# A change to a kernel

A Trainium2 kernel in raw Bass. Each change is traced through the code before it is run; then its result is given, and at the end why.

## The inputs

From the reference program:

~~~python
kernel_name = 'mk_adj_resnorm_d4_adj_r2_82d9f9'
~~~

The reference program's inputs, by name, type and shape:

~~~text
x: float32 [4096, 64]
adj: float32 [4096, 4096]
L0_gnn_weight: float32 [64, 64]
L0_gnn_bias: float32 [64]
L1_gnn_W1: float32 [64, 64]
L1_gnn_wih1: float32 [192, 64]
L1_gnn_whh1: float32 [192, 64]
L1_gnn_bih1: float32 [192]
L1_gnn_bhh1: float32 [192]
L1_gnn_W2: float32 [64, 64]
L1_gnn_wih2: float32 [192, 64]
L1_gnn_whh2: float32 [192, 64]
L1_gnn_bih2: float32 [192]
L1_gnn_bhh2: float32 [192]
L2_gnn_W: float32 [64, 64]
L3_gnn_W: float32 [64, 128]
~~~

## The kernel

This version passes the check below. Lines that stand in the diff are not repeated here, as marked.

~~~python
from contextlib import ExitStack
import concourse.bass as bass
from concourse import mybir
N, D = 4096, 64
P = 128
JB = N // P
GC = 512
G = N // GC
B = GC // P
Q = G // 2
JP = JB // 2
NLOAD = 16
MAX_NEIGH = 100
STEP = 128
KEEP = 127 * STEP
CUT = KEEP - MAX_NEIGH * STEP
SCALE = 256.0
EPS = 1e-5
LAYERS = 5
EARLY = JB - 2 * B
ALU = mybir.AluOpType
ACT = mybir.ActivationFunctionType
AX = mybir.AxisListType.X
F32, F16, BF16 = mybir.dt.float32, mybir.dt.float16, mybir.dt.bfloat16
FP8, I16 = mybir.dt.float8e4, mybir.dt.int16
def build(nc, a):
    with ExitStack() as ctx:
        def sb(name, shape, dt=F32):
            return ctx.enter_context(nc.sbuf_tensor(name, shape, dt))
        def ps(name, shape):
            return ctx.enter_context(nc.psum_tensor(name, shape, F32))
        def sem(name):
            return ctx.enter_context(nc.semaphore(name))
        adjT = sb("adjT", [P, Q, JB, 2 * GC], FP8)
        xm = sb("xm", [P, N])
        xrow = sb("xrow", [P, JB, D])
        hrow = sb("hrow", [P, JB, D])
        S = [sb(f"S{i}", [P, JB, 2 * D], F16) for i in range(2)]
        wgt = sb("wgt", [P, 2, 2, GC], I16)
        yT = sb("yT", [P, 2, GC])
        rz = sb("rz", [P, B, 2 * D])
        nn = sb("nn", [P, B, D])
        t1 = sb("t1", [P, B, D])
        t2 = sb("t2", [P, B, D])
        ts = sb("ts", [P, B, D])
        z = sb("z", [P, B, D])
        zc = sb("zc", [P, B, D])
        sq = sb("sq", [P, B, D])
        stat = sb("stat", [P, 3, 2 * B])
        rstd = sb("rstd", [P, 2 * B])
        mhalf = sb("mhalf", [P, JB])
        ones = sb("ones", [P, GC], BF16)
        cutw = sb("cutw", [P, P], BF16)
        degsum = sb("degsum", [P, JB])
        deg1 = sb("deg1", [P, JB])
        rdeg = sb("rdeg", [P, JB])
        scaleb = sb("scaleb", [P, B])
        dinv = sb("dinv", [P, JB])
        dinvS = sb("dinvS", [P, JB])
        consts = sb("consts", [P, 3 * P])
        tri = sb("tri", [P, P], BF16)
        fix = sb("fix", [P, P], BF16)
        eye8 = sb("eye8", [P, P], FP8)
        w_y = sb("w_y", [P, 4 * D])
        w_g = sb("w_g", [P, 2, 4 * D])
        w_m = t1[:, :, :].rearrange("p b d -> p (b d)").rearrange("p (l c) -> p l c", l=2)
        brow = rz[0:2, :, :].rearrange("p b d -> p (b d)").rearrange("p (l c) -> p l c", l=2)
        b16 = sb("b16", [34, 2, 4 * D], F16)
        bias0 = sb("bias0", [P, D])
        identity = consts[:, 2 * P:3 * P]
        Y = [ps(f"Y{c}", [P, GC]) for c in range(2)]
        both = ps("both", [P, 2, B, 4 * D])
        gates = [both[:, c, :, :] for c in range(2)]
        V = [both[:, 1, 2 * c:2 * c + 2, :].rearrange("p b d -> p (b d)") for c in range(2)]
        turn = [ps(f"turn{c}", [P, GC]) for c in range(2)]
        def rowsum(odd, half):
            return gates[odd][:, 2 * half, :].rearrange("p (b d) -> p b d", d=D)
        wide = [hrow[:, 2 * B * i:2 * B * (i + 1), :] for i in range(3)]
        picked = [rz[:, :, :], hrow[:, 6 * B:8 * B, :].rearrange("p b d -> p (b d)").rearrange("p (b c) -> p b c", c=P)]
        load = [sem(f"load{i}") for i in range(NLOAD)]
        small_in = sem("small_in")
        gate_zero = sem("gate_zero")
        gate_in = sem("gate_in")
        gate_prod = sem("gate_prod")
        gate_const = sem("gate_const")
        x_in = [sem(f"x_in{g}") for g in range(G)]
        consts_in = sem("consts_in")
        const_ready = sem("const_ready")
        bias_added = sem("bias_added")
        v_done = [sem(f"v_done{c}") for c in range(2)]
        w_ready = [sem(f"w_ready{c}") for c in range(2)]
        v_total = [sem(f"v_total{c}") for c in range(2)]
        deg_picked = [sem(f"deg_picked{c}") for c in range(2)]
        deg_in = sem("deg_in")
        deg_step = sem("deg_step")
        dinv_pow = sem("dinv_pow")
        dinv_ready = sem("dinv_ready")
        y_done = sem("y_done")
        y_half = sem("y_half")
        y0_out = [sem(f"y0_out{c}") for c in range(2)]
        y_out = sem("y_out")
        combined = sem("combined")
        sums_read = sem("sums_read")
        rz_ready = sem("rz_ready")
        n_in = sem("n_in")
        n_ready = sem("n_ready")
        chain = sem("chain")
        var_ready = sem("var_ready")
        rstd_ready = sem("rstd_ready")
        rows0_ready = sem("rows0_ready")
        rows_ready = sem("rows_ready")
        turned = sem("turned")
        xT_ready = sem("xT_ready")
        hi_ready = sem("hi_ready")
# ... lines 115 to 120 stand in the diff
        SMALL = 16 * 9
        CONSTS = 9
        block = ctx.enter_context(nc.Block())
        @block.sync
        def _(sp):
            for g in range(G - 1, -1, -1):
                blk = slice(g * B, (g + 1) * B)
                sp.dma_start(xrow[:, blk, :], a["xrow"][:, blk, :]).then_inc(x_in[g], 16)
            sp.dma_start(bias0[:, :], a["bias"].to_broadcast([P, D])).then_inc(small_in, 16)
            for half in range(2):
                rows = slice(half * D, (half + 1) * D)
                sp.dma_start(w_y[rows, 0:D], a["L2W"]).then_inc(small_in, 16)
                sp.dma_start(w_y[rows, D:2 * D], a["L3WT"][D:2 * D, :]).then_inc(small_in, 16)
                sp.dma_start(w_y[rows, 2 * D:3 * D], a["L3WT"][0:D, :]).then_inc(small_in, 16)
                sp.dma_start(w_y[rows, 3 * D:4 * D], a["w0"]).then_inc(small_in, 16)
            for l in range(2):
                for half in range(2):
                    sp.dma_start(w_m[D:P, l, half * D:(half + 1) * D], a[f"W{l + 1}T"]).then_inc(gate_in, 16)
            sp.wait_ge(gate_zero, 3)
            for l in range(2):
                for src, b, rows, at in (("whh", "bhh", slice(0, D), 3 * D), ("wih", "bih", slice(D, P), 2 * D)):
                    w, row = a[f"{src}{l + 1}T"], 1 if b == "bhh" else 0
                    sp.dma_start(w_g[rows, l, 0:2 * D], w[:, 0:2 * D]).then_inc(gate_in, 16)
# ... lines 144 to 153 stand in the diff
                pool.wait_ge(var_ready, n + 1)
                nc.gpsimd.tensor_tensor(rstd[:, 0:blocks], stat[:, 2, 0:blocks], mhalf[:, 0:blocks], ALU.pow)\
                    .then_inc(rstd_ready, 1)
            def split_rows(layer, g):
                blk = slice(g * B, (g + 1) * B)
                pool.wait_ge(rows_ready, (layer - 1) * G + g + 1)
                scale = dinvS[:, blk] if layer == 2 else scaleb[:, 0:B]
                pool.wait_ge(s_ready, (layer + 1) * G + g)
                rows = hrow if layer == 1 else xrow
# ... lines 163 to 169 stand in the diff
                for n in range(JP):
                    i = q * JP + n
                    if i >= NLOAD:
                        pool.wait_ge(load[i % NLOAD], 16 * (i // NLOAD))
                    jp = JP - 1 - n
                    pool.dma_start(adjT[:, q, 2 * jp:2 * jp + 2, :], a["adjT"][q, jp]).then_inc(load[i % NLOAD], 16)
                    if i == 6:
                        pool.wait_ge(const_ready, CONSTS)
                        pool.wait_ge(small_in, SMALL)
# ... lines 179 to 186 stand in the diff
            for g in range(G):
# ... lines 188 to 200 stand in the diff
                if layer == 0:
                    if g >= 2:
                        act.wait_ge(combined, g - 1)
# ... lines 204 to 213 stand in the diff
                nc.scalar.activation(xm[rows, g * GC:(g + 1) * GC], turn[g % 2][rows, :], ACT.Copy).then_inc(xT_ready, 1)
            def hi_of_rows(layer, g):
                blk = slice(g * B, (g + 1) * B)
                hi = S[(layer + 1) % 2][:, blk, 0:D]
                if layer == 2:
                    act.wait_ge(t_ready, G + g + 1)
                    nc.scalar.activation(hi, ts[:, :, :], ACT.Copy).then_inc(hi_ready, 1)
                else:
# ... lines 222 to 231 stand in the diff
                        act.wait_ge(v_done[c], q * JB + t + 1)
                        nc.scalar.activation(wgt[:, c, t % 2, :], V[c][:, :], ACT.Relu).then_inc(w_ready[c], 1)
                take_y(0, 2 * q)
            def gate(layer, g):
                e = layer * G + g
                act.wait_ge(combined, e + 1)
                if e > G:
                    act.wait_ge(rows_ready, e - G)
                nc.scalar.activation(rz[:, :, :], gates[g % 2][:, :, 0:2 * D], ACT.Sigmoid).then_inc(rz_ready, 1)
                act.wait_ge(n_in, e - G + 1)
                nc.scalar.activation(nn[:, :, :], t2[:, :, :], ACT.Tanh).then_inc(n_ready, 1)
            for layer in range(1, LAYERS):
                if layer in TURNS:
                    take_xT(layer, 0)
# ... lines 246 to 257 stand in the diff
        @block.vector
        def _(dve):
            steps = [0]
            def did(ins):
                steps[0] += 1
                ins.then_inc(chain, 1)
            def after():
                dve.wait_ge(chain, steps[0])
            def norm(n, z, zc, sq, dst, ready):
                blocks = z.shape[1]
                after()
                did(nc.vector.tensor_reduce(stat[:, 0, 0:blocks], z, AX, ALU.add))
                after()
                did(nc.vector.scalar_tensor_tensor(out=zc, in0=stat[:, 0, 0:blocks, None].to_broadcast([P, blocks, D]),
                                                   scalar=-1.0 / D, in1=z, op0=ALU.mult, op1=ALU.add))
                after()
                did(nc.vector.tensor_tensor(sq, zc, zc, ALU.mult))
                after()
                did(nc.vector.tensor_reduce(stat[:, 1, 0:blocks], sq, AX, ALU.add))
                after()
                nc.vector.tensor_scalar(stat[:, 2, 0:blocks], stat[:, 1, 0:blocks], 1.0 / D, EPS, ALU.mult, ALU.add)\
                    .then_inc(var_ready, 1)
                dve.wait_ge(rstd_ready, n + 1)
                nc.vector.tensor_tensor(dst, zc, rstd[:, 0:blocks, None].to_broadcast([P, blocks, D]), ALU.mult)\
                    .then_inc(ready, 1)
            def take_y(layer, g):
                e = layer * G + g
                if layer == 0:
                    dve.wait_ge(y_done, e + 1)
                    if g >= 2:
                        dve.wait_ge(combined, g - 1)
                    nc.vector.tensor_copy(yT[:, 1, :], Y[1][:, :]).then_inc(y0_out[1], 1)
                else:
                    dve.wait_ge(y_half, e - G + 1)
                    nc.vector.tensor_tensor(xm[D:P, g * GC:(g + 1) * GC], Y[e % 2][D:P, :], yT[D:P, e % 2, :], ALU.add)\
                        .then_inc(y_out, 1)
            def rows0(q):
                pair = xrow[:, 2 * q * B:(2 * q + 2) * B, :]
                if q == 0:
                    dve.wait_ge(bias_added, 1)
                dve.wait_ge(combined, 2 * q + 2)
                did(nc.vector.tensor_tensor(wide[0].rearrange("p (c b) d -> p c (b d)", c=2), gates[0][:, 0:4:2, :],
                                            pair.rearrange("p (c b) d -> p c (b d)", c=2), ALU.add))
                norm(q, wide[0], wide[1], wide[2], pair, rows0_ready)
            def pick_degree(q, c):
                dve.wait_ge(v_total[c], q + 1)
                nc.vector.tensor_tensor(picked[c], V[c][:, :].rearrange("p (b c) -> p b c", c=P),
                                        identity[:, None, :].to_broadcast([P, B, P]), ALU.mult)\
                    .then_inc(deg_picked[c], 1)
            def sum_degree(q):
                for c in range(2):
                    e = 2 * q + c
                    dve.wait_ge(deg_picked[c], q + 1)
                    nc.vector.tensor_reduce(degsum[:, e * B:(e + 1) * B], picked[c], AX, ALU.add).then_inc(deg_in, 1)
            def split_rows0(q):
                blk = slice(2 * q * B, (2 * q + 2) * B)
                dve.wait_ge(rows0_ready, q + 1)
                did(nc.vector.tensor_scalar(S[1][:, blk, 0:D], xrow[:, blk, :], SCALE, None, ALU.mult))
# ... lines 316 to 337 stand in the diff
                                    ALU.mult).then_inc(const_ready, 1)
            dve.wait_ge(gate_in, 16 * 20)
            nc.vector.tensor_scalar(w_g[0:D, :, :], w_g[0:D, :, :], 1.0 / SCALE, None, ALU.mult).then_inc(gate_const, 1)
# ... lines 341 to 357 stand in the diff
                nc.vector.tensor_scalar(deg1[:, :], degsum[:, :], -1.0 / STEP, 1.0 - CUT / STEP, ALU.mult, ALU.add)\
                    .then_inc(deg_step, 1)
                dve.wait_ge(deg_step, 1)
                nc.vector.reciprocal(rdeg[:, :], deg1[:, :]).then_inc(dinv_ready, 1)
            def gated(layer, g, old):
                e = layer * G + g
                dve.wait_ge(rz_ready, e - G + 1)
                did(nc.vector.tensor_tensor(t1[:, :, :], rz[:, :, 0:D], gates[g % 2][:, :, 3 * D:4 * D], ALU.mult))
                after()
                nc.vector.tensor_tensor(t2[:, :, :], t1[:, :, :], gates[g % 2][:, :, 2 * D:3 * D], ALU.add).then_inc(n_in, 1)
                dve.wait_ge(n_ready, e - G + 1)
                did(nc.vector.tensor_tensor(t1[:, :, :], old, nn[:, :, :], ALU.subtract))
                after()
                did(nc.vector.tensor_tensor(t2[:, :, :], t1[:, :, :], rz[:, :, D:2 * D], ALU.mult))
                after()
                did(nc.vector.tensor_tensor(z[:, :, :], t2[:, :, :], nn[:, :, :], ALU.add))
                after()
            degrees()
            for layer in range(1, LAYERS):
                if layer == 2:
# ... lines 378 to 386 stand in the diff
                    if layer == 1:
                        gated(1, g, xrow[:, blk, :])
                        nc.vector.tensor_scalar(hrow[:, blk, :], z[:, :, :], 0.0, None, ALU.max).then_inc(rows_ready, 1)
                        if 1 <= g < G - 1:
                            take_y(1, g + 1)
                        continue
                    if layer == 2:
                        gated(2, g, hrow[:, blk, :])
                        did(nc.vector.scalar_tensor_tensor(out=z[:, :, :], in0=z[:, :, :], scalar=0.0,
                                                           in1=xrow[:, blk, :], op0=ALU.max, op1=ALU.add))
                        if 1 <= g < G - 1:
                            take_y(2, g + 1)
                    if layer == 3:
                        dve.wait_ge(combined, e + 1)
                        nc.vector.tensor_tensor(t2[:, :, :], rowsum(g % 2, 0),
                                                dinv[:, blk, None].to_broadcast([P, B, D]), ALU.mult).then_inc(sums_read, 1)
                        dve.wait_ge(sums_read, g + 1)
# ... lines 404 to 416 stand in the diff
                n = TURNS[layer] + g
                if n >= 2:
                    pe.wait_ge(xT_ready, n - 1)
                if g < 2:
                    pe.wait_ge(s_ready, layer * G + g + 1)
                for b in range(B):
                    s, to = S[layer % 2][:, g * B + b, :], slice(b * P, (b + 1) * P)
                    if layer == 4:
                        mm = nc.tensor.matmul(turn[g % 2][:, to], s, eye8[:, :], start=True, stop=True)
                    else:
                        nc.tensor.matmul(turn[g % 2][0:D, to], s[:, 0:D], eye8[:, :], start=True, stop=False)
                        mm = nc.tensor.matmul(turn[g % 2][0:D, to], s[:, D:2 * D], eye8[:, :], start=False, stop=True)
                mm.then_inc(turned, 1)
            def combine(layer, g):
                e = layer * G + g
                if layer == 0:
                    pe.wait_ge(y0_out[g % 2], g // 2 + 1)
                    if g >= 2:
                        pe.wait_ge(rows0_ready, g // 2)
# ... lines 436 to 442 stand in the diff
                    pe.wait_ge(deg_picked[0], Q)
                    pe.wait_ge(deg_picked[1], Q)
                elif layer in (1, 2):
                    pe.wait_ge(n_in, e - G - 1)
                elif layer == 3 and g < 2:
# ... lines 448 to 455 stand in the diff
                    if layer in (1, 2):
                        l, to = layer - 1, gates[g % 2][:, b, :]
                        nc.tensor.matmul(to, ones[0:34, 0:P], b16[:, l, :], start=True, stop=False)
                        mm = nc.tensor.matmul(to, xm[:, c0:c0 + P], w_g[:, l, :], start=False, stop=True)
                    if layer == 3:
                        mm = nc.tensor.matmul(rowsum(g % 2, 0)[:, b, :], y, w_y[:, 0:D], start=True, stop=True)
                    if layer == 4:
                        nc.tensor.matmul(rowsum(g % 2, 0)[:, b, :], y, w_y[:, D:2 * D], start=True, stop=True)
                        mm = nc.tensor.matmul(rowsum(g % 2, 1)[:, b, :], xm[:, c0:c0 + P], w_y[:, 2 * D:3 * D],
                                              start=True, stop=True)
                mm.then_inc(combined, 1)
            def weigh(q, t, c):
                if t == 0 and q >= 1:
                    pe.wait_ge(y0_out[c], q)
                jb = JB - 1 - t
                if q == 0 and t % B == 0:
                    pe.wait_ge(s_ready, t // B + 1)
                mm = nc.tensor.matmul(Y[c][:, :], S[0][:, jb, :], wgt[:, c, t % 2, :].bitcast(BF16),
# ... lines 474 to 480 stand in the diff
                    if t % 2 == 0:
                        i = q * JP + t // 2
                        pe.wait_ge(load[i % NLOAD], 16 * (i // NLOAD + 1))
                    for c in range(2):
                        if t == 0:
                            if q >= 1:
                                pe.wait_ge(deg_picked[c], q)
# ... lines 488 to 493 stand in the diff
                        nc.tensor.matmul(V[c][:, :], tri[:, :], adj_tile(q, jb, c), start=False, stop=False,
# ... lines 495 to 512 stand in the diff
                    weigh(q, JB - 1, c)
            def product(layer, g, first, last):
                if first == last:
                    return
                if first == 0:
                    if layer == 1 and g < 2:
# ... lines 519 to 528 stand in the diff
                        for b in range(B):
                            mm = nc.tensor.matmul(Y[g % 2][:, b * P:(b + 1) * P], S[1][:, g * B + b, :], eye8[:, :],
# ... lines 531 to 541 stand in the diff
                if layer == 1:
                    combine(0, G - 2)
                combine(layer - 1, G - 1)
                first_two(layer, c, t)
                if layer in TURNS:
                    transpose_features(layer, 0)
                    transpose_features(layer, 1)
# ... lines 549 to 565 stand in the diff
    import concourse.bacc as bacc
    from concourse.bass_utils import run_bass_kernel_spmd
    def flat(v):
        return np.ascontiguousarray(v)
    x, adj = np.asarray(x), np.asarray(adj)
    behind = np.tril(np.ones((P, P), np.float32), -1)
    eye = np.eye(P, dtype=np.float32)
    tri = KEEP * eye - STEP * behind
    arrays = {
        "adjT": flat(adj.reshape(Q, 2 * GC, JP, 2, P).transpose(0, 2, 4, 3, 1)).reshape(Q, JP, P, 4 * GC),
        "xrow": flat(x.reshape(JB, P, D).transpose(1, 0, 2)),
        "consts": flat(np.concatenate([tri, -STEP - tri, eye], axis=1)),
        "w0": flat(L0_gnn_weight), "bias": flat(np.asarray(L0_gnn_bias).reshape(1, D)),
        "W1T": flat(np.asarray(L1_gnn_W1).T), "W2T": flat(np.asarray(L1_gnn_W2).T),
        "wih1T": flat(np.asarray(L1_gnn_wih1).T), "wih2T": flat(np.asarray(L1_gnn_wih2).T),
        "whh1T": flat(np.asarray(L1_gnn_whh1).T), "whh2T": flat(np.asarray(L1_gnn_whh2).T),
        "bih1": flat(np.asarray(L1_gnn_bih1).reshape(1, 3 * D)), "bhh1": flat(np.asarray(L1_gnn_bhh1).reshape(1, 3 * D)),
        "bih2": flat(np.asarray(L1_gnn_bih2).reshape(1, 3 * D)), "bhh2": flat(np.asarray(L1_gnn_bhh2).reshape(1, 3 * D)),
        "L2W": flat(L2_gnn_W), "L3WT": flat(np.asarray(L3_gnn_W).T),
    }
# ... lines 586 to 593 stand in the diff
~~~

## The check

Each version is built for the chip and then run in the instruction-level simulator with its race detector on. The run must end, and the outputs must be finite and agree with the reference within bounds. A version can fail by a data race, a semaphore race, a deadlock, NaN or inf, wrong values, a read of memory that it has not written, or a refusal by the build. The simulator fills memory that was never written with NaN and refuses most reads of bytes that still belong to an earlier tile.

## Change 1, to the kernel above

~~~diff
--- before.py
+++ after.py
@@ -115,6 +115,8 @@
         t_ready = sem("t_ready")
         s_ready = sem("s_ready")
         stored = sem("stored")
+        UNITS = [[(g * B, B) for g in range(G)] for _ in range(LAYERS)]
+        UNITS[-1][-1:] = [(JB - B, B // 2), (JB - B // 2, B // 2)]
         def adj_tile(q, jb, c):
             return adjT[:, q, jb, c * GC:(c + 1) * GC]
         TURNS = {1: 0, 2: G, 4: 2 * G}
@@ -144,10 +146,10 @@
                     sp.dma_start(w_g[rows, l, at:at + D], w[:, 2 * D:3 * D]).then_inc(gate_in, 16)
                     sp.dma_start(brow[row:row + 1, l, 0:2 * D], a[f"{b}{l + 1}"][:, 0:2 * D]).then_inc(gate_in, 16)
                     sp.dma_start(brow[row:row + 1, l, at:at + D], a[f"{b}{l + 1}"][:, 2 * D:3 * D]).then_inc(gate_in, 16)
-            for g in range(G):
-                sp.wait_ge(rows_ready, 3 * G + g + 1)
-                sp.dma_start(a["out"][g], xrow[:, g * B:(g + 1) * B, :]).then_inc(stored, 16)
-            sp.wait_ge(stored, 16 * G)
+            for u, (b0, nb) in enumerate(UNITS[-1]):
+                sp.wait_ge(rows_ready, 3 * G + u + 1)
+                sp.dma_start(a["out"][:, b0:b0 + nb, :], xrow[:, b0:b0 + nb, :]).then_inc(stored, 16)
+            sp.wait_ge(stored, 16 * len(UNITS[-1]))
         @block.gpsimd
         def _(pool):
             def root(n, blocks):
@@ -163,7 +165,7 @@
                 nc.gpsimd.tensor_tensor(ts[:, :, :], rows[:, blk, :], scale[:, :, None].to_broadcast([P, B, D]), ALU.mult)\
                     .then_inc(t_ready, 1)
                 pool.wait_ge(t_ready, (layer - 1) * G + g + 1)
-                pool.wait_ge(hi_ready, layer * G + g + 1)
+                pool.wait_ge(hi_ready, (layer - 1) * G + g + 1)
                 s = S[(layer + 1) % 2][:, blk, :]
                 nc.gpsimd.tensor_tensor(s[:, :, D:2 * D], ts[:, :, :], s[:, :, 0:D], ALU.subtract).then_inc(s_ready, 1)
             for q in range(Q):
@@ -179,8 +181,9 @@
                         pool.wait_ge(s_ready, G)
                         nc.gpsimd.tensor_tensor(xrow[:, :, :], xrow[:, :, :],
                                                 bias0[:, None, :].to_broadcast([P, JB, D]), ALU.add).then_inc(bias_added, 1)
-                    if q >= 1 and n == 13:
-                        root(q - 1, 2 * B)
+                    if q >= 2 and n == 13:
+                        root(q - 2, 2 * B)
+            root(Q - 2, 2 * B)
             root(Q - 1, 2 * B)
             pool.wait_ge(deg_step, 1)
             nc.gpsimd.tensor_tensor(dinv[:, :], deg1[:, :], mhalf[:, :], ALU.pow).then_inc(dinv_pow, 1)
@@ -188,13 +191,14 @@
                 split_rows(1, g)
             pool.wait_ge(dinv_ready, 2)
             for layer in (2, 3, 4):
-                for g in range(G):
-                    root(Q + (layer - 2) * G + g, B)
+                for g, (_, nb) in enumerate(UNITS[layer]):
+                    root(Q + (layer - 2) * G + g, nb)
                     if layer < 4:
                         split_rows(layer, g)
         @block.scalar
         def _(act):
-            act.dma_start(consts[:, :], a["consts"]).then_inc(consts_in, 16)
+            act.dma_start(consts[:, 0:P], a["consts"][:, 0:P]).then_inc(consts_in, 16)
+            act.dma_start(consts[:, P:3 * P], a["consts"][:, P:3 * P]).then_inc(consts_in, 16)
             def take_y(layer, g):
                 e = layer * G + g
                 act.wait_ge(y_done, e + 1)
@@ -204,10 +208,11 @@
                     nc.scalar.activation(yT[:, 0, :], Y[0][:, :], ACT.Copy).then_inc(y0_out[0], 1)
                     return
                 act.wait_ge(combined, e - 1)
+                nb = UNITS[layer][g][1]
                 if layer in (1, 2):
                     nc.scalar.activation(yT[D:P, e % 2, :], Y[e % 2][0:D, :], ACT.Copy).then_inc(y_half, 1)
                 else:
-                    nc.scalar.activation(yT[:, e % 2, :], Y[e % 2][:, :], ACT.Copy).then_inc(y_out, 1)
+                    nc.scalar.activation(yT[:, e % 2, 0:nb * P], Y[e % 2][:, 0:nb * P], ACT.Copy).then_inc(y_out, 1)
             def take_xT(layer, g):
                 act.wait_ge(turned, TURNS[layer] + g + 1)
                 rows = slice(0, P if layer == 4 else D)
@@ -222,10 +227,6 @@
                     act.wait_ge(rows_ready, (layer - 1) * G + g + 1)
                     rows = hrow if layer == 1 else xrow
                     nc.scalar.activation(hi, rows[:, blk, :], ACT.Copy, scale=SCALE).then_inc(hi_ready, 1)
-            for g in range(G - 1, -1, -1):
-                blk = slice(g * B, (g + 1) * B)
-                act.wait_ge(x_in[g], 16)
-                nc.scalar.activation(S[0][:, blk, 0:D], xrow[:, blk, :], ACT.Copy, scale=SCALE).then_inc(hi_ready, 1)
             for q in range(Q):
                 for t in range(JB):
                     for c in range(2):
@@ -246,12 +247,12 @@
                     take_xT(layer, 1)
                 take_y(layer, 0)
                 take_y(layer, 1)
-                for g in range(G):
+                for g in range(len(UNITS[layer])):
                     if layer in (1, 2):
                         gate(layer, g)
-                    if 1 <= g < G - 1:
-                        if layer in TURNS:
-                            take_xT(layer, g + 1)
+                    if 1 <= g < G - 1 and layer in TURNS:
+                        take_xT(layer, g + 1)
+                    if 1 <= g < len(UNITS[layer]) - 1:
                         take_y(layer, g + 1)
                     if layer < 4:
                         hi_of_rows(layer, g)
@@ -316,22 +317,26 @@
                 after()
                 nc.vector.scalar_tensor_tensor(out=S[1][:, blk, D:2 * D], in0=xrow[:, blk, :], scalar=SCALE,
                                                in1=S[1][:, blk, 0:D], op0=ALU.mult, op1=ALU.subtract).then_inc(s_ready, 2)
-            nc.vector.memset(w_g[:, :, :], 0.0).then_inc(gate_zero, 1)
-            nc.vector.memset(brow[:, :, :], 0.0).then_inc(gate_zero, 1)
-            nc.vector.memset(b16[:, :, :], 0.0).then_inc(gate_zero, 1)
-            nc.vector.memset(mhalf[:, :], -0.5).then_inc(const_ready, 1)
-            nc.vector.memset(scaleb[:, :], SCALE).then_inc(const_ready, 1)
             nc.vector.memset(cutw[:, :], -float(CUT) / P).then_inc(const_ready, 1)
             nc.vector.memset(ones[:, :], 1.0).then_inc(const_ready, 1)
+            nc.vector.memset(brow[:, :, :], 0.0).then_inc(gate_zero, 1)
+            nc.vector.memset(w_g[:, :, :], 0.0).then_inc(gate_zero, 1)
             dve.wait_ge(consts_in, 16)
             nc.vector.tensor_copy(tri[:, :], consts[:, 0:P]).then_inc(const_ready, 1)
+            dve.wait_ge(consts_in, 32)
             nc.vector.tensor_copy(fix[:, :], consts[:, P:2 * P]).then_inc(const_ready, 1)
-            nc.vector.tensor_copy(eye8[:, :], consts[:, 2 * P:3 * P], saturate=False).then_inc(const_ready, 1)
             for g in range(G - 1, -1, -1):
                 blk = slice(g * B, (g + 1) * B)
-                dve.wait_ge(hi_ready, G - g)
+                dve.wait_ge(x_in[g], 16)
+                did(nc.vector.tensor_scalar(S[0][:, blk, 0:D], xrow[:, blk, :], SCALE, None, ALU.mult))
+                after()
                 nc.vector.scalar_tensor_tensor(out=S[0][:, blk, D:2 * D], in0=xrow[:, blk, :], scalar=SCALE,
                                                in1=S[0][:, blk, 0:D], op0=ALU.mult, op1=ALU.subtract).then_inc(s_ready, 1)
+                if g == G - 1:
+                    nc.vector.memset(b16[:, :, :], 0.0).then_inc(gate_zero, 1)
+                    nc.vector.memset(mhalf[:, :], -0.5).then_inc(const_ready, 1)
+                    nc.vector.memset(scaleb[:, :], SCALE).then_inc(const_ready, 1)
+                    nc.vector.tensor_copy(eye8[:, :], consts[:, 2 * P:3 * P], saturate=False).then_inc(const_ready, 1)
             dve.wait_ge(small_in, SMALL)
             nc.vector.tensor_scalar(w_y[:, 0:3 * D], w_y[:, 0:3 * D], 1.0 / SCALE, None, ALU.mult).then_inc(const_ready, 1)
             nc.vector.tensor_scalar(w_y[:, 3 * D:4 * D], w_y[:, 3 * D:4 * D], 2.0 ** (127 - MAX_NEIGH) / SCALE, None,
@@ -341,17 +346,24 @@
             nc.vector.tensor_copy(b16[0:2, :, :], brow[:, :, :]).then_inc(gate_const, 1)
             dve.wait_ge(gate_const, 2)
             nc.vector.tensor_tensor(b16[32:34, :, :], brow[:, :, :], b16[0:2, :, :], ALU.subtract).then_inc(gate_const, 1)
-            dve.wait_ge(gate_prod, 1)
-            nc.vector.tensor_scalar(w_g[D:P, :, :], gates[0][D:P, 0:4:2, :], 1.0 / SCALE, None, ALU.mult).then_inc(gate_const, 1)
-            dve.wait_ge(gate_const, 4)
+            dve.wait_ge(gate_const, 3)
             for q in range(Q):
+                if q == Q - 1:
+                    rows0(q - 1)
+                    split_rows0(q - 1)
                 pick_degree(q, 0)
                 pick_degree(q, 1)
                 take_y(0, 2 * q + 1)
+                if q == 0:
+                    dve.wait_ge(gate_prod, 2)
+                    nc.vector.tensor_scalar(w_g[D:P, :, :], gates[0][D:P, 0:4:2, :], 1.0 / SCALE, None, ALU.mult).then_inc(gate_const, 1)
                 if q < Q - 1:
                     sum_degree(q)
-                rows0(q)
-                split_rows0(q)
+                if 1 <= q < Q - 1:
+                    rows0(q - 1)
+                    split_rows0(q - 1)
+            rows0(Q - 1)
+            split_rows0(Q - 1)
             def degrees():
                 sum_degree(Q - 1)
                 dve.wait_ge(deg_in, G)
@@ -378,9 +390,9 @@
                     dve.wait_ge(dinv_pow, 1)
                     nc.vector.tensor_scalar(dinvS[:, :], dinv[:, :], SCALE, None, ALU.mult).then_inc(dinv_ready, 1)
                     dve.wait_ge(dinv_ready, 2)
-                for g in range(G):
+                for g, (b0, nb) in enumerate(UNITS[layer]):
                     e = layer * G + g
-                    blk = slice(g * B, (g + 1) * B)
+                    blk = slice(b0, b0 + nb)
                     if layer in (1, 2) and g == 0:
                         take_y(layer, 0)
                         take_y(layer, 1)
@@ -404,13 +416,13 @@
                         did(nc.vector.tensor_tensor(z[:, :, :], t2[:, :, :], xrow[:, blk, :], ALU.add))
                     if layer == 4:
                         dve.wait_ge(combined, e + 1)
-                        did(nc.vector.tensor_tensor(t2[:, :, :], rowsum(g % 2, 0),
-                                                    rdeg[:, blk, None].to_broadcast([P, B, D]), ALU.mult))
+                        did(nc.vector.tensor_tensor(t2[:, 0:nb, :], rowsum(g % 2, 0)[:, 0:nb, :],
+                                                    rdeg[:, blk, None].to_broadcast([P, nb, D]), ALU.mult))
                         after()
-                        nc.vector.tensor_tensor(t1[:, :, :], t2[:, :, :], rowsum(g % 2, 1), ALU.add).then_inc(sums_read, 1)
+                        nc.vector.tensor_tensor(t1[:, 0:nb, :], t2[:, 0:nb, :], rowsum(g % 2, 1)[:, 0:nb, :], ALU.add).then_inc(sums_read, 1)
                         dve.wait_ge(sums_read, G + g + 1)
-                        did(nc.vector.tensor_tensor(z[:, :, :], t1[:, :, :], xrow[:, blk, :], ALU.add))
-                    norm(Q + (layer - 2) * G + g, z[:, :, :], zc[:, :, :], sq[:, :, :], xrow[:, blk, :], rows_ready)
+                        did(nc.vector.tensor_tensor(z[:, 0:nb, :], t1[:, 0:nb, :], xrow[:, blk, :], ALU.add))
+                    norm(Q + (layer - 2) * G + g, z[:, 0:nb, :], zc[:, 0:nb, :], sq[:, 0:nb, :], xrow[:, blk, :], rows_ready)
         @block.tensor
         def _(pe):
             def transpose_features(layer, g):
@@ -436,7 +448,7 @@
                 else:
                     pe.wait_ge(y_out, e - G + 1)
                 if layer in (1, 2, 4):
-                    pe.wait_ge(xT_ready, TURNS[layer] + g + 1)
+                    pe.wait_ge(xT_ready, TURNS[layer] + min(g + 1, G))
                 if layer == 1 and g == 0:
                     pe.wait_ge(rows0_ready, Q)
                 elif layer == 1 and g == 1:
@@ -448,8 +460,9 @@
                     pe.wait_ge(n_in, 2 * G - 1 + g)
                 elif layer >= 3:
                     pe.wait_ge(sums_read, e - 3 * G - 1)
-                for b in range(B):
-                    c0 = g * GC + b * P
+                b0, nb = UNITS[layer][g]
+                for b in range(nb):
+                    c0 = (b0 + b) * P
                     y = yT[:, g % 2, b * P:(b + 1) * P]
                     if layer == 0:
                         mm = nc.tensor.matmul(rowsum(0, g % 2)[:, b, :], y, w_y[:, 3 * D:4 * D], start=True, stop=True)
@@ -474,7 +487,7 @@
                                       start=(t == 0), stop=(t == JB - 1), skip_group_check=True)
                 if t == JB - 1:
                     mm.then_inc(y_done, 1)
-            pe.wait_ge(const_ready, CONSTS - 2)
+            pe.wait_ge(const_ready, 3)
             for q in range(Q):
                 for t in range(JB):
                     jb = JB - 1 - t
@@ -488,6 +501,8 @@
                             nc.tensor.matmul(V[c][:, :], cutw[:, :], ones[:, :], start=True, stop=False,
                                              skip_group_check=True)
                         else:
+                            if q == 0 and t == 1:
+                                pe.wait_ge(const_ready, 4)
                             pe.wait_ge(w_ready[c], q * JB + t)
                             nc.tensor.matmul(V[c][:, :], fix[:, :], adj_tile(q, jb + 1, c), start=False, stop=False,
                                              skip_group_check=True)
@@ -495,18 +510,20 @@
                                          skip_group_check=True).then_inc(v_done[c], 1)
                         if t >= 1:
                             weigh(q, t - 1, c)
-                    if q == 0 and t == 16:
-                        pe.wait_ge(gate_in, 16 * 20)
-                        for l in range(2):
-                            mm = nc.tensor.matmul(gates[0][:, 2 * l, :], w_m[D:P, l, :], w_g[D:P, l, :], start=True, stop=True)
-                        mm.then_inc(gate_prod, 1)
-                    if q >= 1 and t == 3:
-                        if q == 1:
-                            pe.wait_ge(const_ready, CONSTS)
-                            pe.wait_ge(gate_const, 4)
+                    if q == Q - 1 and t == 3:
                         combine(0, 2 * q - 2)
                         combine(0, 2 * q - 1)
+                if q == 0:
+                    pe.wait_ge(gate_in, 16 * 20)
+                if q == 1:
+                    pe.wait_ge(const_ready, CONSTS)
+                    pe.wait_ge(gate_const, 4)
                 for c in range(2):
+                    if q == 0:
+                        mm = nc.tensor.matmul(gates[0][:, 2 * c, :], w_m[D:P, c, :], w_g[D:P, c, :], start=True, stop=True)
+                        mm.then_inc(gate_prod, 1)
+                    elif q < Q - 1:
+                        combine(0, 2 * q - 2 + c)
                     pe.wait_ge(w_ready[c], (q + 1) * JB)
                     nc.tensor.matmul(V[c][:, :], fix[:, :], adj_tile(q, 0, c), start=False, stop=True,
                                      skip_group_check=True).then_inc(v_total[c], 1)
@@ -519,10 +536,13 @@
                         pe.wait_ge(y0_out[g], Q)
                     else:
                         pe.wait_ge(y_out, (layer - 1) * G + g - 1)
+                b0, nb = UNITS[layer][g]
+                q, c0 = b0 // (2 * B), b0 % (2 * B) * P
+                cols = adjT[:, q, :, c0:c0 + nb * P]
                 for jb in range(first, last):
                     if g < 2 and jb % B == 0:
                         pe.wait_ge(s_ready, layer * G + jb // B + 1)
-                    mm = nc.tensor.matmul(Y[g % 2][:, :], S[layer % 2][:, jb, :], adj_tile(g // 2, jb, g % 2),
+                    mm = nc.tensor.matmul(Y[g % 2][:, 0:nb * P], S[layer % 2][:, jb, :], cols[:, jb, :],
                                           start=(jb == 0), stop=(jb == JB - 1), skip_group_check=True)
                 if last == JB:
                     if layer == 3:
@@ -531,11 +551,13 @@
                                                   start=False, stop=True, skip_group_check=True)
                     mm.then_inc(y_done, 1)
             def first_two(layer, a, b):
-                for g, lo, hi, at in ((0, 0, EARLY, 0), (1, 0, EARLY, EARLY), (0, EARLY, JB, 2 * EARLY),
-                                      (1, EARLY, JB, JB + EARLY)):
-                    x, y = max(a, at), min(b, at + hi - lo)
-                    if x < y:
-                        product(layer, g, lo + x - at, lo + y - at)
+                at = 0
+                for lo, hi in ((0, EARLY), (EARLY, JB - B), (JB - B, JB)):
+                    for g in range(2):
+                        x, y = max(a, at), min(b, at + hi - lo)
+                        if x < y:
+                            product(layer, g, lo + x - at, lo + y - at)
+                        at += hi - lo
             for layer in range(1, LAYERS):
                 c, t = {1: (7, 48), 2: (9, 50), 3: (9, 50), 4: (5, 50)}[layer]
                 first_two(layer, 0, c)
@@ -549,17 +571,21 @@
                 first_two(layer, t, 62)
                 combine(layer, 0)
                 first_two(layer, 62, 64)
-                for g in range(2, G):
+                for g in range(2, len(UNITS[layer])):
                     c, t = {1: (9, 14), 2: (9, 14), 3: (5, 14), 4: (5, 14)}[layer]
                     if g == 2:
-                        c, t = {1: (16, 20), 2: (12, 18), 3: (8, 26), 4: (8, 12)}[layer]
+                        c, t = {1: (16, 20), 2: (16, 18), 3: (8, 26), 4: (8, 12)}[layer]
+                    if g == 3 and layer == 2:
+                        c, t = 20, 22
+                    if g == G and layer == 4:
+                        c, t = 10, 10
                     product(layer, g, 0, c)
                     combine(layer, g - 1)
                     product(layer, g, c, t)
-                    if layer in TURNS:
+                    if layer in TURNS and g < G:
                         transpose_features(layer, g)
                     product(layer, g, t, JB)
-            combine(LAYERS - 1, G - 1)
+            combine(LAYERS - 1, len(UNITS[-1]) - 1)
 def kernel(x, adj, L0_gnn_weight, L0_gnn_bias, L1_gnn_W1, L1_gnn_wih1, L1_gnn_whh1, L1_gnn_bih1, L1_gnn_bhh1,
            L1_gnn_W2, L1_gnn_wih2, L1_gnn_whh2, L1_gnn_bih2, L1_gnn_bhh2, L2_gnn_W, L3_gnn_W):
     import numpy as np
@@ -586,8 +612,8 @@
     nc = bacc.Bacc("TRN2", target_bir_lowering=False, num_devices=1)
     aps = {n: nc.dram_tensor(f"in_{n}", v.shape, mybir.dt.from_np(v.dtype), kind="ExternalInput").ap()
            for n, v in arrays.items()}
-    aps["out"] = nc.dram_tensor("out_rows", (G, P, B * D), F32, kind="ExternalOutput").ap()
+    aps["out"] = nc.dram_tensor("out_rows", (P, JB, D), F32, kind="ExternalOutput").ap()
     build(nc, aps)
     r = run_bass_kernel_spmd(nc, [{f"in_{n}": v for n, v in arrays.items()}], core_ids=[0])
     rows = r.results[0]["out_rows"]
-    return flat(rows.reshape(G, P, B, D).transpose(0, 2, 1, 3)).reshape(N, D)
+    return flat(rows.reshape(P, JB, D).transpose(1, 0, 2)).reshape(N, D)
~~~

### Trace

1. Hunks in diff order.
- `UNITS` is defined: layers 0 to 3 have 8 units of 4 blocks, and layer 4 has 9, the last two being (28,2) and (30,2).
- SP: the stores follow the units, and `out` becomes (P, JB, D).
- Pool: the `hi_ready` threshold drops by G. Roots run one pair later. Layer 4 runs 9 roots.
- Scalar: the `consts` load becomes two DMAs, both incrementing `consts_in`. The layer-0 hi copies go. `take_y` is narrowed to `nb`.
- Vector: memsets are reordered and the hi copies are added. The `w_g[D:P]` step moves into q=0, and `rows0` is delayed.
- Tensor: the `const_ready` waits become 3 and then 4. The gate product moves to the end of q=0. Layer-0 combines move to the ends of q=1 and q=2. `first_two` is reordered, and products use `cols`.
- Host: the output reshape changes.

2. Is the output layout right? `rows.reshape(P, JB, D).transpose(1, 0, 2)` puts row jb*128+p in place. SP stores blocks 0-3, and so on to 28-29 and 30-31. `rows_ready` reaches 3*8+9 = 33, the last wait is 24+8+1 = 33, and `stored` totals 144. This is consistent.

3. Does `hi_ready` still match? The removed scalar loop gave 8 increments and the wait `rows_ready`-fed hi of layer 1 is now the first. The pool waits `(layer - 1) * G + g + 1`, which is 1 at layer 1, g=0, and 24 at layer 3, g=7. The removed wait `act.wait_ge(x_in[g], 16)` reappears as `dve.wait_ge(x_in[g], 16)`. The hi write into S[0] is followed by `after()` before it is read.

4. `const_ready`: in vector program order the increments are cutw 1, ones 2, tri 3, fix 4, mhalf 5, scaleb 6, eye8 7, then the two `w_y` steps 8 and 9. PE waits 3 before using cutw, ones and tri, and 4 at q=0, t=1 before `fix[:, :]`. It waits 9 before the first combine. All increments come from one engine with a strict FIFO queue, so the partial values have one meaning.

5. `consts_in`: the two scalar-queue DMAs are
`act.dma_start(consts[:, 0:P], ...).then_inc(consts_in, 16)` and
`act.dma_start(consts[:, P:3 * P], ...).then_inc(consts_in, 16)`.
Nothing waits between them, so both are in flight. The vector engine then runs `dve.wait_ge(consts_in, 16)` and reads `consts[:, 0:P]` into `tri`. Can the second DMA supply part or all of those 16? Each DMA covers 128 partitions, so it runs on 16 SDMA engines and each engine posts +1. The Trainium skill's page on DMA bandwidth and descriptors states that completion is not FIFO per issuing engine. It also states that two in-flight DMAs sharing one semaphore can meet an intermediate multiple of 16 before the earlier one has landed. For example, 10 increments from the first and 6 from the second give 16 while six engines' share of `consts[:, 0:P]` is missing. No other line protects the `tri` copy. The later wait for 32 covers the total, hence `fix`, `eye8` and `identity`, but comes after the `tri` read.

6. Is this pattern used elsewhere in the kernel? `x_in[g]` has one semaphore per block load. `load[i % NLOAD]` reuses a slot only after `pool.wait_ge(load[i % NLOAD], 16 * (i // NLOAD))`. `small_in` is awaited at 144 and `gate_in` at 320. `stored` is awaited only at its total. The intermediate wait on `consts_in` is therefore the only one among the printed lines with another DMA outstanding on the same semaphore that was issued without a wait for the first.

7. `gate_zero`: brow, w_g and b16 give 3, and SP waits 3 before loading. The b16 memset now follows the first `x_in[7]`, whose DMA SP issued before its wait. There is no cycle.

8. Gate product: PE waits `gate_in` 320 and writes `gates[0]` blocks 0 and 2, in that tensor's two banks; V and Y lie in other banks. It increments `gate_prod` twice. The vector engine waits 2 at q=0, reads, and makes `gate_const` 4. PE waits `gate_const` 4 at the end of q=1 before `combine(0, 0)` overwrites those columns. `w_m` aliases t1, whose first visible vector write is in layer 1. `brow` aliases rz, which `pick_degree(0, 0)` overwrites only after `dve.wait_ge(gate_const, 3)`.

9. Layer-0 order: the end of q=1 combines 0 and 1, and the vector engine then runs `rows0(0)`, which wants `combined` 2. The end of q=2 combines 2 and 3 after `rows0_ready` 1. At q=3, t=3 PE combines 4 and 5 after `rows0_ready` 2, and `rows0(2)` wants `combined` 6. Layer 1 combines 6 and 7 after `rows0_ready` 3. Scalar `take_y(0, 2)` wants `combined` 1, given at the end of q=1 before the last weigh. Pool `root(0)` sits at i=45 and needs only q=1 work, whose loads 16-31 are issued. `root(1)` at i=61 needs only q=2 work. The order holds without a cycle.

10. `sum_degree(0)` is now followed by `pick_degree(1, 0)` without a chain step. The reads precede the overwrite on one strict FIFO engine, and the write also needs `v_total[0]` at 2, a whole PE pass later. This is a small remaining doubt, weaker than step 5.

11. Layer 4, last unit: b0=30 gives q=3 and c0=768, so `cols` covers 768:1024, in bounds. `product` waits `y_out` 31, `combine` waits `y_out` 33 and `sums_read` 15, and `xT_ready` is capped at 24. Root index 4+16+8 = 28 matches `rstd_ready` 29. The widths in `product` and `take_y` are 256 columns. `product(4, 8, 10, 10)` returns at once.

12. `first_two`: segment lengths 24, 24, 4, 4, 4, 4 add to 64, and each product starts at 0 and ends at 32. Waits of 8*layer+jb//4+1 reach at most 8*layer+8. Layer 1's first piece ends at 7, needing `s_ready` 10, which `split_rows0(0)` supplies.

13. Weighing: the arithmetic of units, banks and roots closes. The fault that remains is in the opening instructions. The wait for 16 on `consts_in` can be met by increments of either DMA, making it a semaphore race with a stale `tri` read behind it. It would be met before anything else, and is forecast as an ambiguous wait rather than wrong values.

Verdict before the run: it fails with a semaphore race (chance of passing: 22 in 100).

### Result

The version failed with a semaphore race.

~~~text
SemaphoreRace: DVE (I-1240) waits for semaphore $129 consts_in >= 16, which can be met by Activation (I-434) (incremented it to 16) and also by Activation (I-435) (incremented it to 32): on hardware the wait may pass after either.
~~~

## Trying a fix

Step 5 found it. DVE (I-1240) is the wait for 16 on `consts_in` before the copy to `tri`; Activation (I-434) and (I-435) are the two `consts` loads, which bring the count to 16 and 32. Each load needs its own semaphore; step 6 finds no second such wait.

~~~diff
--- before.py
+++ after.py
@@ -86,4 +86,5 @@
         x_in = [sem(f"x_in{g}") for g in range(G)]
         consts_in = sem("consts_in")
+        consts_rest = sem("consts_rest")
         const_ready = sem("const_ready")
         bias_added = sem("bias_added")
@@ -199,5 +200,5 @@
         def _(act):
             act.dma_start(consts[:, 0:P], a["consts"][:, 0:P]).then_inc(consts_in, 16)
-            act.dma_start(consts[:, P:3 * P], a["consts"][:, P:3 * P]).then_inc(consts_in, 16)
+            act.dma_start(consts[:, P:3 * P], a["consts"][:, P:3 * P]).then_inc(consts_rest, 16)
             def take_y(layer, g):
                 e = layer * G + g
@@ -324,5 +325,5 @@
             dve.wait_ge(consts_in, 16)
             nc.vector.tensor_copy(tri[:, :], consts[:, 0:P]).then_inc(const_ready, 1)
-            dve.wait_ge(consts_in, 32)
+            dve.wait_ge(consts_rest, 16)
             nc.vector.tensor_copy(fix[:, :], consts[:, P:2 * P]).then_inc(const_ready, 1)
             for g in range(G - 1, -1, -1):
~~~

Each semaphore now has one DMA and one full count, so 16 on `consts_in` means that `consts[:, 0:P]` has landed, and `consts_rest` covers `fix`, `eye8` and `identity`. The cost is one more semaphore, well inside the 256. The main risk is a fault the first one hid: `pick_degree(1, 0)` overwrites what `sum_degree(0)` reads with no chain step between, though both run in order on one engine. The delayed `rows0` order traces without a cycle. Chance of passing: 84 in 100.

The patched version failed with a data race.

~~~text
RaceCondition: Single-core race (core 0)
WRITE(rz) without proper synchronization with prior op READ(rz) which is DVE instruction #36, but this WRITE is only synchronized with DVE instructions through #35.
Prior Instruction I-1297 : DVE TensorReduce wait:S[deg_picked0]>=1 out=[dt.float32@degsum_set:[[32, 128], [1, 4]]] in=[dt.float32@rz_set:[[512, 128], [128, 4], [1, 128]]] op=AluOpType.add axis=AxisListType.X  update:S[deg_in]++1
Current Instruction I-1301 : DVE TensorTensor wait:S[v_total0]>=2 out=[dt.float32@rz_set:[[512, 128], [1, 512]]] in=[dt.float32@both_set+1024:[[2048, 128], [1, 512]], dt.float32@consts_set+256:[[384, 128], [0, 4], [1, 128]]] op=AluOpType.mult  update:S[deg_picked0]++1
~~~

### A second try, on top of the first

The first fault is gone: no wait on `consts_in` is reported, and one that it hid now shows. READ(rz) is DVE instruction #36, I-1297, the reduction of `picked[0]` in `sum_degree(0)`. The write is I-1301, the multiply in `pick_degree(1, 0)`, which is synchronized with DVE only through #35. It waits for `v_total0` at 2, and that chain starts from earlier work, since PE never waits for `deg_in`. Before the change `rows0(0)` and its chain waits stood between the two; moving it to q = 1 took them away. Step 10 called this order safe. The repair has to make the write wait for the sums of the pair before. They bring `deg_in` to 2 * q, so `pick_degree` waits for that count from q = 1, which covers `picked[1]` and the later pairs too.

~~~diff
--- before.py
+++ after.py
@@ -303,4 +303,6 @@
                 norm(q, wide[0], wide[1], wide[2], pair, rows0_ready)
             def pick_degree(q, c):
+                if q >= 1:
+                    dve.wait_ge(deg_in, 2 * q)
                 dve.wait_ge(v_total[c], q + 1)
                 nc.vector.tensor_tensor(picked[c], V[c][:, :].rearrange("p (b c) -> p b c", c=P),
~~~

`sum_degree(q - 1)` always comes before `pick_degree(q, 0)` in the vector stream, so `deg_in` reaches 2, 4 and 6 in time and no deadlock follows. `sum_degree(Q - 1)` runs later, in `degrees()`, and its increments are ordered after these waits. The waits of `norm` still guard its own buffers, and `wide` does not meet `picked[1]`. What remains is a third hidden fault, in the delayed `rows0` order or in the nine units of layer 4, whose counts trace correctly. Chance of passing: 85 in 100.

The patched version passed the check.

The pass confirms both repairs together and bears out that nothing else failed; it was not run on a chip. Both faults are cured and the early `tri` copy stays. For `c = 0` the count is one higher than needed: `2 * q - 1` would cover `picked[0]`. The second try says that step 10 "called this order safe", but that step ended with "a small remaining doubt". Its "PE never waits for `deg_in`" holds for the printed lines.

## Why change 1 failed

The rule comes from the first message and from the Trainium skill's page on DMA bandwidth and descriptors: two DMAs in flight on one semaphore can mix their increments, so only the total of both shows what has landed. Before the change one DMA loaded all of `consts`, and 16 was that total. By that page a chip could be harmed too, with partitions of `consts[:, 0:P]` still stale at the `tri` copy (not run).

For the second fault the rule is the check's, as the second message gives it for two DVE instructions: the write needs synchronization with the earlier read of its bytes, even on the same engine. Nothing printed shows whether a chip would give wrong values there.

The trace in hindsight. The forecast of a semaphore race was right, and by the right cause. Step 5 decided it, and its example recounts correctly, since 10 + 6 = 16 leaves six engines' share missing. Step 6 compared the other DMA semaphores, and its totals of 144 and 320 hold.

Step 10 found the place of the second fault but rated it too low. It leaned on the order within one engine and on the wait for `v_total[0]` at 2, and the check accepted neither as covering the read. The later PE pass could not help, because what it waited for did not include that sum. Step 13 then placed the remaining fault in the opening instructions alone, which the second message shows to be wrong.

The first failing run left steps 9, 11 and 12 open. The pass of the patched version bears out that their order has no deadlock and that the nine units of layer 4 give right values, with the added waits in place.

To carry over. When one DMA load is split in two so that its first part can be used early, check whether both parts increment one semaphore. While both can be in flight, a wait below their total does not identify which part landed. The early part then needs its own semaphore, or the second load must be ordered after the first one's full count or after the wait for it. When a change moves work away from between a read and the next write of the same buffer, check which wait still orders the two.
